# First hand-synchronised kernel: masked cross-attention plus 4-bit Hadamard/ternary FFN, pipelined over five engines

A Trainium2 kernel in raw Bass, reviewed for correctness before it was run.

## The reference

~~~python
import numpy as np
import jax
import jax.numpy as jnp
def _softmax(x, axis=-1):
    return jax.nn.softmax(x, axis=axis)
def _gelu(x):
    return jax.nn.gelu(x, approximate=True)
def _silu(x):
    return jax.nn.silu(x)
def _sigmoid(x):
    return jax.nn.sigmoid(x)
def _layernorm(x, axis=-1, eps=1e-05):
    m = jnp.mean(x, axis=axis, keepdims=True)
    v = jnp.var(x, axis=axis, keepdims=True)
    return (x - m) / jnp.sqrt(v + eps)
def _scatter_add(tgt, idx, src, axis=0):
    return tgt.at[idx].add(src)
def _segment_sum(src, seg, n):
    return jax.ops.segment_sum(src, seg, n)
kernel_name = 'mk_xattn_ffn_d1_seqx_r2_9a7529'
def setup_inputs(seed: int=0):
    np.random.seed(seed)
    _w = jnp.asarray
    def _rec_inputs():
        import jax
        import jax.numpy as jnp
        _rk = jax.random.key(seed)
        x = -0.0003929 + 0.9999 * jax.random.normal(jax.random.fold_in(_rk, 1), (4, 1024, 512), jnp.float32)
        _lenS = 1024 - jax.random.randint(jax.random.fold_in(_rk, 7), (4,), 0, max(1, 1024 // 4) + 1, jnp.int32)
        _lenS2 = 1024 - jax.random.randint(jax.random.fold_in(_rk, 8), (4,), 0, max(1, 1024 // 4) + 1, jnp.int32)
        _ctx_1024P = jax.random.normal(jax.random.fold_in(_rk, 11), (4, 16, 512), jnp.float32)
        _ctx_1024c = jax.random.dirichlet(jax.random.fold_in(_rk, 511), 0.3 * jnp.ones((16,), jnp.float32), (4, 1024))
        _ctx_1024t = jnp.einsum('bsk,bkd->bsd', _ctx_1024c, _ctx_1024P)
        _ctx_1024t = _ctx_1024t * jax.lax.rsqrt(jnp.mean(jnp.square(_ctx_1024t)) + 1e-12) * 0.953939
        ctx_1024 = 2.81802e-05 + 1.00001 * (_ctx_1024t + 0.3 * jax.random.normal(jax.random.fold_in(_rk, 611), (4, 1024, 512), jnp.float32))
        return (x, ctx_1024)
    x, ctx_1024 = _rec_inputs()
    def _L0_xattn_setup():
        import jax, jax.numpy as jnp
        import numpy as np
        B, L, D = (4, 2048, 512)
        key = jax.random.key(seed)
        k1, k2 = jax.random.split(key)
        Q = jax.random.normal(k1, (B, L, D), dtype=jnp.float32)
        K = jax.random.normal(k2, (B, L, D), dtype=jnp.float32)
        return {'Q': Q, 'K': K}
    _L0_xattn_all = _L0_xattn_setup()
    _L0_xattn_in = {k: v for k, v in _L0_xattn_all.items() if k in ()}
    del _L0_xattn_all
    def _L0_ffn_setup():
        import jax, jax.numpy as jnp
        import numpy as np
        IN_FEATURES = 512
        ACT_BITS = 4
        def _hadamard(size: int) -> np.ndarray:
            h = np.array([[1.0]], dtype=np.float64)
            while h.shape[0] < size:
                h = np.block([[h, h], [h, -h]])
            return (h / np.sqrt(size)).astype(np.float32)
        def _quantize_activations(x, bits=ACT_BITS):
            pos = 2 ** (bits - 1) - 1
            neg = 2 ** (bits - 1)
            scale = jnp.clip(jnp.max(jnp.abs(jax.lax.stop_gradient(x)), axis=-1, keepdims=True), 1e-05) / pos
            q = jnp.clip(jnp.round(x / scale), -neg, pos) * scale
            return x + jax.lax.stop_gradient(q - x)
        def _ternary_quantize_ste(w):
            scale = jnp.clip(jnp.mean(jnp.abs(jax.lax.stop_gradient(w)), axis=1, keepdims=True), 1e-05)
            n = w / scale
            tern = jnp.where(n > 0.5, 1.0, jnp.where(n < -0.5, -1.0, 0.0))
            q = tern * scale
            return w + jax.lax.stop_gradient(q - w)
        key = jax.random.key(seed)
        k1, k2 = jax.random.split(key)
        x = jax.random.normal(k1, (8, 4096, IN_FEATURES), dtype=jnp.float32)
        bound = 1.0 / np.sqrt(IN_FEATURES)
        weight = jax.random.uniform(k2, (512, IN_FEATURES), dtype=jnp.float32, minval=-bound, maxval=bound)
        return {'x': x, 'weight': weight}
    _L0_ffn_all = _L0_ffn_setup()
    _L0_ffn_in = {k: v for k, v in _L0_ffn_all.items() if k in ('weight',)}
    del _L0_ffn_all
    return {'x': x, 'ctx_1024': ctx_1024, 'L0_ffn_weight': _L0_ffn_in['weight']}
def reference(x, ctx_1024, L0_ffn_weight):
    import jax
    import jax.numpy as jnp
    def _L0_xattn_ref(Q, K):
        import jax, jax.numpy as jnp
        import numpy as np
        B, L, D = (4, 2048, 512)
        scores = jnp.einsum('btd,bsd->bts', K, K)
        Lq = Q.shape[1]
        mask = jnp.tril(jnp.ones((Lq, Lq), dtype=scores.dtype))
        scores = scores * mask[None, :, :]
        Q_proj = jnp.einsum('bts,bsd->btd', scores, Q)
        return Q + Q_proj
    def _L0_ffn_ref(x, weight):
        import jax, jax.numpy as jnp
        import numpy as np
        IN_FEATURES = 512
        ACT_BITS = 4
        def _hadamard(size: int) -> np.ndarray:
            h = np.array([[1.0]], dtype=np.float64)
            while h.shape[0] < size:
                h = np.block([[h, h], [h, -h]])
            return (h / np.sqrt(size)).astype(np.float32)
        def _quantize_activations(x, bits=ACT_BITS):
            pos = 2 ** (bits - 1) - 1
            neg = 2 ** (bits - 1)
            scale = jnp.clip(jnp.max(jnp.abs(jax.lax.stop_gradient(x)), axis=-1, keepdims=True), 1e-05) / pos
            q = jnp.clip(jnp.round(x / scale), -neg, pos) * scale
            return x + jax.lax.stop_gradient(q - x)
        def _ternary_quantize_ste(w):
            scale = jnp.clip(jnp.mean(jnp.abs(jax.lax.stop_gradient(w)), axis=1, keepdims=True), 1e-05)
            n = w / scale
            tern = jnp.where(n > 0.5, 1.0, jnp.where(n < -0.5, -1.0, 0.0))
            q = tern * scale
            return w + jax.lax.stop_gradient(q - w)
        H = jnp.asarray(_hadamard(IN_FEATURES))
        xh = x @ H
        xq = _quantize_activations(xh)
        wq = _ternary_quantize_ste(weight)
        return jnp.einsum('bsi,oi->bso', xq, wq)
    x = x + _L0_xattn_ref(_layernorm(x, axis=-1), ctx_1024)
    x = x + _L0_ffn_ref(_layernorm(x, axis=-1), L0_ffn_weight)
    return x
_drawn_inputs = setup_inputs
def setup_inputs(seed=0):
    import zlib
    import numpy as np
    out = dict(_drawn_inputs(seed))
    spreads = {}
    factors = {'L0_ffn_weight': 200.0}
    for name, (base, spread) in spreads.items():
        noise = np.random.default_rng([zlib.crc32(name.encode()), seed]).standard_normal(out[name].shape)
        drawn = base * np.exp(spread * noise) if base else spread * noise
        out[name] = jnp.asarray(drawn.astype(out[name].dtype))
    for name, factor in factors.items():
        out[name] = (out[name] * factor).astype(out[name].dtype)
    return out
~~~

## The kernel

A first version; none has passed the check yet.

The kernel keeps one batch resident and computes causal K·Kᵀ scores applied to LayerNorm(x), then the Hadamard, 4-bit activation and ternary-weight FFN, with residuals. Scores, values and the Hadamard input are split into F32R high and low parts so that fast matmuls keep near-fp32 accuracy, and an identity matmul on the diagonal tile folds in the `Q +` term. Every engine runs a ten-slot schedule per batch in its own `Fori`, ordered by monotone semaphores. The next batch's K transposes and first score tiles are worked off in the current batch's slots.

~~~python
from contextlib import ExitStack
import concourse.bass as bass
from concourse import mybir
ALU = mybir.AluOpType
ACT = mybir.ActivationFunctionType
AX_X = mybir.AxisListType.X
F32 = mybir.dt.float32
F32R = mybir.dt.float32r
BF16 = mybir.dt.bfloat16
P = 128
B, L, D = 4, 1024, 512
NT = L // P
NC = D // P
HALF = L // 2
HT = NT // 2
EPS = 1e-5
QPOS, QNEG = 7.0, -8.0
QMIN = 1e-5
ROUND = 1.5 * 2.0**23
CONSTS = 3 * 16
ITEMS = [("kt", j) for j in range(NT)] + [("s0", j) for j in range(HT)] + [("s1", j) for j in range(NT)]
NI = len(ITEMS)
EARLY = NT + HT + 1
SLOTS = NT + 2
OWN = list(range(EARLY, NI))
FRONT_A = [[(0, OWN[2 * s])] for s in range(HT)] + [[(1, 2 * s)] for s in range(HT)] \
    + [[(1, NT)], [(1, NT + 2), (1, NT + 3)]]
FRONT_B = [[(0, k) for k in OWN[2 * s + 1:2 * s + 2]] for s in range(HT)] + [[(1, 2 * s + 1)] for s in range(HT)] \
    + [[(1, NT + 1)], [(1, NT + 4)]]
def score_span(kind, j):
    low, high = (0, HALF) if kind == "s0" else (HALF, L)
    return max(low, P * j), high
def score_base(kind, j):
    return sum(score_span(kind, i)[1] - score_span(kind, i)[0] for i in range(j))
def has_diagonal(kind, j):
    return kind != "kt" and score_span(kind, j)[0] == P * j
def diagonals_before(b, k):
    return NT * b + sum(has_diagonal(*ITEMS[i]) for i in range(k))
def build(nc, x_in, ctx_in, w_in, ident_in, had_in, mask_in, out):
    with ExitStack() as stack:
        def sb(name, shape, dt=F32):
            return stack.enter_context(nc.sbuf_tensor(name, shape, dt))
        def sem(name):
            return stack.enter_context(nc.semaphore(name))
        def bank(name):
            return stack.enter_context(nc.psum_tensor(name, [P, D], F32))
        ps_item = [bank(f"ps_item{i}") for i in range(2)]
        ps_att = [bank(f"ps_att{i}") for i in range(2)]
        ps_ut = bank("ps_ut")
        ps_had = bank("ps_had")
        ps_qt = bank("ps_qt")
        ps_ffn = bank("ps_ffn")
        ident = sb("ident", [P, P])
        ident_r = sb("ident_r", [P, P], F32R)
        had = sb("had", [P, P])
        had_r = sb("had_r", [P, P], F32R)
        mask = sb("mask", [P, P])
        mean_scales = sb("mean_scales", [P, 2])
        minus_half = sb("minus_half", [P, 1])
        round_up = sb("round_up", [P, 1])
        round_down = sb("round_down", [P, 1])
        eps = sb("eps", [P, 2])
        ones = sb("ones", [P, P])
        w_raw = sb("w_raw", [P, NC, D])
        w_abs = sb("w_abs", [P, NC])
        w_scale = sb("w_scale", [P, NC])
        w_thr = sb("w_thr", [P, NC])
        w_nthr = sb("w_nthr", [P, NC])
        w_tern = sb("w_tern", [P, NC, D])
        w_diag = sb("w_diag", [P, NC, P])
        w_t = sb("w_t", [P, NC, D], BF16)
        w_row = sb("w_row", [P, D])
        k_raw = sb("k_raw", [P, NT, D])
        kt_hi = sb("kt_hi", [P, NC, L], F32R)
        kt_lo = sb("kt_lo", [P, NC, L], F32R)
        x_raw = sb("x_raw", [P, NT, D])
        q_hi = sb("q_hi", [P, NT, D], F32R)
        q_lo = sb("q_lo", [P, NT, D], F32R)
        n_half = {"s0": score_base("s0", HT), "s1": score_base("s1", NT)}
        a_hi = {h: sb(f"a_hi_{h}", [P, n], F32R) for h, n in n_half.items()}
        a_lo = {h: sb(f"a_lo_{h}", [P, n], F32R) for h, n in n_half.items()}
        q_full = sb("q_full", [P, 2, D])
        z = sb("z", [P, 4, D])
        pairs = sb("pairs", [P, 2, NC, P])
        u = sb("u", [P, 2, NC, P])
        ut_hi = sb("ut_hi", [P, D], F32R)
        ut_lo = sb("ut_lo", [P, D], F32R)
        junk = sb("junk", [P, D])
        v = sb("v", [P, D])
        qt = sb("qt", [P, NC, P], BF16)
        y = sb("y", [P, 4, D])
        bn = sb("bn", [P, NT, 6])
        mv = sb("mv", [P, NT, 2])
        var_eps = sb("var_eps", [P, NT])
        rstd = sb("rstd", [P, NT])
        z_sum = sb("z_sum", [P, NT])
        z_mean = sb("z_mean", [P, NT, 2])
        z_sq = sb("z_sq", [P, NT])
        z_sq_eps = sb("z_sq_eps", [P, NT])
        z_rstd = sb("z_rstd", [P, NT])
        h_max = sb("h_max", [P, NT])
        h_top = sb("h_top", [P, NT])
        h_inv = sb("h_inv", [P, NT])
        q_inv = sb("q_inv", [P, NT])
        q_scale = sb("q_scale", [P, NT])
        const_in = sem("const_in")
        weight_in = sem("weight_in")
        k_in = [sem(f"k_in{j}") for j in range(NT)]
        x_in_sem = [sem(f"x_in{j}") for j in range(NT)]
        stored = [sem(f"stored{i}") for i in range(4)]
        item_done = sem("item_done")
        att_done = sem("att_done")
        ut_done = sem("ut_done")
        had_done = sem("had_done")
        qt_done = sem("qt_done")
        ffn_done = sem("ffn_done")
        wt_done = sem("wt_done")
        item_hi = sem("item_hi")
        q_hi_done = sem("q_hi_done")
        sq_done = sem("sq_done")
        ut_hi_done = sem("ut_hi_done")
        v_done = sem("v_done")
        qt_copied = sem("qt_copied")
        wt_copied = sem("wt_copied")
        dve_const = sem("dve_const")
        masked = sem("masked")
        item_lo = sem("item_lo")
        bn_done = sem("bn_done")
        mv_done = sem("mv_done")
        q_done = sem("q_done")
        z_done = sem("z_done")
        z_mean_done = sem("z_mean_done")
        u0_done = sem("u0_done")
        ut_lo_done = sem("ut_lo_done")
        max_done = sem("max_done")
        top_done = sem("top_done")
        inv_done = sem("inv_done")
        q_inv_done = sem("q_inv_done")
        clipped = sem("clipped")
        y_scaled = sem("y_scaled")
        w_step = sem("w_step")
        pool_const = sem("pool_const")
        var_eps_done = sem("var_eps_done")
        rstd_done = sem("rstd_done")
        q_lo_done = sem("q_lo_done")
        pairs_done = sem("pairs_done")
        u_done = sem("u_done")
        z_eps_done = sem("z_eps_done")
        z_rstd_done = sem("z_rstd_done")
        y_done = sem("y_done")
        k_rows = ctx_in.rearrange("b (j p) d -> p (b j) d", p=P)
        x_rows = x_in.rearrange("b (j p) d -> p (b j) d", p=P)
        out_rows = out.rearrange("b (j p) d -> p (b j) d", p=P)
        def f32(ap):
            return ap.bitcast(F32)
        def item_parts(k):
            kind, j = ITEMS[k]
            ps = ps_item[k % 2]
            if kind == "kt":
                rows = slice(P * j, P * j + P)
                return ps[:].rearrange("p (c t) -> p c t", c=NC), kt_hi[:, :, rows], kt_lo[:, :, rows]
            first, end = score_span(kind, j)
            at = score_base(kind, j)
            cols = slice(at, at + end - first)
            return ps[:, 0:end - first], a_hi[kind][:, cols], a_lo[kind][:, cols]
        block = stack.enter_context(nc.Block())
        @block.sync
        def _(sp):
            def load_k(b, j):
                sp.dma_start(k_raw[:, j:j + 1, :], k_rows[:, bass.ds(NT * b + j, 1), :]).then_inc(k_in[j], 16)
            def load_x(b, j):
                sp.dma_start(x_raw[:, j:j + 1, :], x_rows[:, bass.ds(NT * b + j, 1), :]).then_inc(x_in_sem[j], 16)
            def batch(b, last):
                for s in range(SLOTS):
                    if not last and s < HT:
                        for j in (2 * s, 2 * s + 1):
                            sp.wait_ge(item_done, NI * b + j + 1)
                            load_k(b + 1, j)
                    if not last and s < NT:
                        sp.wait_ge(z_done, NT * b + s + 1)
                        load_x(b + 1, s)
                    if s >= 2:
                        i = s - 2
                        sp.wait_ge(y_done, NT * b + i + 1)
                        sp.dma_start(out_rows[:, bass.ds(NT * b + i, 1), :], y[:, i % 4:i % 4 + 1, :]).then_inc(
                            stored[i % 4], 16)
            sp.dma_start(ident[:], ident_in).then_inc(const_in, 16)
            load_k(0, 0)
            load_k(0, 1)
            load_x(0, 0)
            sp.dma_start(had[:], had_in).then_inc(const_in, 16)
            sp.dma_start(mask[:], mask_in).then_inc(const_in, 16)
            for j in range(2, NT):
                load_k(0, j)
            sp.dma_start(w_raw[:], w_in.rearrange("(k p) i -> p k i", p=P)).then_inc(weight_in, 16)
            for j in range(1, NT):
                load_x(0, j)
            with sp.Fori(0, B - 1) as b:
                batch(b, False)
            batch(B - 1, True)
            for i in range(4):
                sp.wait_ge(stored[i], 16 * B * NT // 4)
        @block.tensor
        def _(pe):
            def item(b, k):
                kind, j = ITEMS[k]
                ps = ps_item[k % 2]
                if not (isinstance(b, int) and b == 0 and k < 2):
                    pe.wait_ge(item_lo, NI * b + k - 1)
                if kind == "kt":
                    pe.wait_ge(k_in[j], 16 * b + 16)
                    for c in range(NC):
                        last = nc.tensor.transpose(ps[:, P * c:P * c + P], k_raw[:, j, P * c:P * c + P], ident[:])
                    last.then_inc(item_done, 1)
                    return
                first, end = score_span(kind, j)
                pe.wait_ge(item_lo, NI * b + (HT if kind == "s0" else NT))
                n = end - first
                steps = [(c, l, r) for l, r in ((kt_hi, kt_hi), (kt_hi, kt_lo), (kt_lo, kt_hi)) for c in range(NC)]
                for n_step, (c, l, r) in enumerate(steps):
                    last = nc.tensor.matmul(ps[:, 0:n], l[:, c, P * j:P * j + P], r[:, c, first:end],
                                            start=(n_step == 0), stop=(n_step == len(steps) - 1 and first != P * j))
                if first == P * j:
                    last = nc.tensor.matmul(ps[:, 0:P], ident_r[:], ident_r[:], start=False, stop=True)
                last.then_inc(item_done, 1)
            def attention(b, i):
                kind = "s0" if i < HT else "s1"
                pe.wait_ge(item_lo, NI * b + ITEMS.index((kind, i)) + 1)
                pe.wait_ge(q_lo_done, NT * b + i + 1)
                pe.wait_ge(q_hi_done, NT * b + i + 1)
                n = 0
                for j in range(i + 1):
                    at = score_base(kind, j) + P * i - score_span(kind, j)[0]
                    for l, r in ((a_hi, q_hi), (a_hi, q_lo), (a_lo, q_hi)):
                        last = nc.tensor.matmul(ps_att[i % 2][:], l[kind][:, at:at + P], r[:, j, :],
                                                start=(n == 0), stop=(n == 3 * i + 2))
                        n += 1
                last.then_inc(att_done, 1)
            def transpose_u(b, i):
                pe.wait_ge(u_done, NT * b + i + 1)
                pe.wait_ge(u0_done, NT * b + i + 1)
                for c in range(NC):
                    last = nc.tensor.transpose(ps_ut[:, P * c:P * c + P], u[:, i % 2, c, :], ident[:])
                last.then_inc(ut_done, 1)
            def hadamard(b, i):
                pe.wait_ge(ut_lo_done, NT * b + i + 1)
                for c in range(NC):
                    cols = slice(P * c, P * c + P)
                    nc.tensor.matmul(ps_had[:, cols], ut_hi[:, cols], had_r[:], start=True, stop=False)
                    last = nc.tensor.matmul(ps_had[:, cols], ut_lo[:, cols], had_r[:], start=False, stop=True)
                last.then_inc(had_done, 1)
            def transpose_q(b, i):
                pe.wait_ge(clipped, NT * b + i + 1)
                for c in range(NC):
                    last = nc.tensor.transpose(ps_qt[:, P * c:P * c + P], v[:, P * c:P * c + P], ident[:])
                last.then_inc(qt_done, 1)
            def ffn(b, i):
                pe.wait_ge(qt_copied, NT * b + i + 1)
                pe.wait_ge(y_scaled, NT * b + i)
                for c in range(NC):
                    last = nc.tensor.matmul(ps_ffn[:], qt[:, c, :], w_t[:, c, :], start=(c == 0), stop=(c == NC - 1))
                last.then_inc(ffn_done, 1)
            def batch(b, last):
                for s in range(SLOTS):
                    for off, k in FRONT_A[s]:
                        if not (last and off):
                            item(b + off, k)
                    if s < NT:
                        attention(b, s)
                    if 1 <= s <= NT:
                        transpose_u(b, s - 1)
                    if s >= 2:
                        transpose_q(b, s - 2)
                    for off, k in FRONT_B[s]:
                        if not (last and off):
                            item(b + off, k)
                    if s >= 2:
                        ffn(b, s - 2)
                    if 1 <= s <= NT:
                        hadamard(b, s - 1)
            pe.wait_ge(const_in, CONSTS)
            for k in range(NT):
                item(0, k)
            pe.wait_ge(dve_const, 2)
            for k in range(NT, EARLY):
                item(0, k)
            for c in range(NC):
                pe.wait_ge(w_step, 3 * NC + 4)
                if c >= 2:
                    pe.wait_ge(wt_copied, c - 1)
                for k in range(NC):
                    last = nc.tensor.transpose(ps_att[c % 2][:, P * k:P * k + P], w_tern[:, k, P * c:P * c + P], ident[:])
                last.then_inc(wt_done, 1)
            for k in range(NC):
                last = nc.tensor.matmul(ps_ffn[:, P * k:P * k + P], ones[:], w_diag[:, k, :], start=True, stop=True)
            last.then_inc(wt_done, 1)
            pe.wait_ge(wt_copied, NC)
            with pe.Fori(0, B - 1) as b:
                batch(b, False)
            batch(B - 1, True)
        @block.scalar
        def _(act):
            def item(b, k):
                ps, hi, _ = item_parts(k)
                if has_diagonal(*ITEMS[k]):
                    act.wait_ge(masked, diagonals_before(b, k) + 1)
                else:
                    act.wait_ge(item_done, NI * b + k + 1)
                nc.scalar.copy(hi, ps).then_inc(item_hi, 1)
            def values_hi(b, i):
                act.wait_ge(q_done, NT * b + i + 1)
                nc.scalar.copy(q_hi[:, i, :], q_full[:, i % 2, :]).then_inc(q_hi_done, 1)
            def square(b, i):
                act.wait_ge(z_mean_done, NT * b + i + 1)
                nc.scalar.activation(junk[:], z[:, i % 4, :], ACT.Square, bias=z_mean[:, i, 0:1],
                                     accum_out=z_sq[:, i:i + 1]).then_inc(sq_done, 1)
            def split_u(b, i):
                act.wait_ge(ut_done, NT * b + i + 1)
                nc.scalar.copy(ut_hi[:], ps_ut[:]).then_inc(ut_hi_done, 1)
            def quantise(b, i):
                act.wait_ge(q_inv_done, NT * b + i + 1)
                nc.scalar.activation(v[:], ps_had[:], ACT.Identity, bias=round_up[:],
                                     scale=q_inv[:, i:i + 1]).then_inc(v_done, 1)
            def copy_qt(b, i):
                act.wait_ge(qt_done, NT * b + i + 1)
                nc.scalar.activation(qt[:], ps_qt[:].rearrange("p (c t) -> p c t", c=NC), ACT.Identity,
                                     bias=round_down[:]).then_inc(qt_copied, 1)
            def batch(b, last):
                for s in range(SLOTS):
                    for off, k in FRONT_A[s]:
                        if not (last and off):
                            item(b + off, k)
                    if s >= 2:
                        quantise(b, s - 2)
                    if 1 <= s <= NT:
                        split_u(b, s - 1)
                    if s < NT:
                        square(b, s)
                    if s >= 2:
                        copy_qt(b, s - 2)
                    for off, k in FRONT_B[s]:
                        if not (last and off):
                            item(b + off, k)
                    if s < NT - 1:
                        values_hi(b, s + 1)
                    if s == NT and not last:
                        values_hi(b + 1, 0)
            for k in range(NT):
                item(0, k)
            values_hi(0, 0)
            for k in range(NT, EARLY):
                item(0, k)
            for c in range(NC):
                act.wait_ge(wt_done, c + 1)
                nc.scalar.copy(w_t[:, c, :], ps_att[c % 2][:]).then_inc(wt_copied, 1)
            act.wait_ge(pool_const, 5)
            with act.Fori(0, B - 1) as b:
                batch(b, False)
            batch(B - 1, True)
        @block.vector
        def _(dve):
            def item(b, k):
                ps, hi, lo = item_parts(k)
                if has_diagonal(*ITEMS[k]):
                    dve.wait_ge(item_done, NI * b + k + 1)
                    nc.vector.tensor_tensor(ps[:, 0:P], ps[:, 0:P], mask[:], ALU.mult).then_inc(masked, 1)
                dve.wait_ge(item_hi, NI * b + k + 1)
                nc.vector.tensor_tensor(lo, ps, f32(hi), ALU.subtract).then_inc(item_lo, 1)
            def statistics(b, i):
                dve.wait_ge(x_in_sem[i], 16 * b + 16)
                nc.vector.bn_stats(bn[:, i, :], x_raw[:, i, :])
            def mean_variance(i):
                nc.vector.bn_aggr(mv[:, i, :], bn[:, i, :]).then_inc(mv_done, 1)
            def values(b, i):
                dve.wait_ge(rstd_done, NT * b + i + 1)
                nc.vector.tensor_scalar(q_full[:, i % 2, :], x_raw[:, i, :], mv[:, i, 0:1], rstd[:, i:i + 1],
                                        ALU.subtract, ALU.mult).then_inc(q_done, 1)
            def residual(b, i):
                dve.wait_ge(att_done, NT * b + i + 1)
                nc.vector.scalar_tensor_tensor(out=z[:, i % 4, :], in0=ps_att[i % 2][:], scalar=1.0, in1=x_raw[:, i, :],
                                               op0=ALU.mult, op1=ALU.add,
                                               accum_out=z_sum[:, i:i + 1]).then_inc(z_done, 1)
                dve.wait_ge(z_done, NT * b + i + 1)
                nc.vector.tensor_scalar(z_mean[:, i, :], mean_scales[:], z_sum[:, i:i + 1], None,
                                        ALU.mult).then_inc(z_mean_done, 1)
            def first_chunk(b, i):
                dve.wait_ge(pairs_done, 2 * (NT * b + i) + 1)
                dve.wait_ge(z_mean_done, NT * b + i + 1)
                nc.vector.scalar_tensor_tensor(out=u[:, i % 2, 0, :], in0=pairs[:, i % 2, 0, :],
                                               scalar=z_mean[:, i, 1:2], in1=pairs[:, i % 2, 1, :],
                                               op0=ALU.subtract, op1=ALU.add).then_inc(u0_done, 1)
            def split_u(b, i):
                dve.wait_ge(ut_hi_done, NT * b + i + 1)
                nc.vector.tensor_tensor(ut_lo[:], ps_ut[:], f32(ut_hi[:]), ALU.subtract).then_inc(ut_lo_done, 1)
            def row_scale(b, i):
                at = slice(i, i + 1)
                dve.wait_ge(had_done, NT * b + i + 1)
                nc.vector.tensor_reduce(h_max[:, at], ps_had[:], AX_X, ALU.max,
                                        apply_absolute_value=True).then_inc(max_done, 1)
                dve.wait_ge(max_done, NT * b + i + 1)
                dve.wait_ge(z_rstd_done, NT * b + i + 1)
                nc.vector.tensor_scalar(h_top[:, at], h_max[:, at], z_rstd[:, at], QMIN, ALU.mult,
                                        ALU.max).then_inc(top_done, 1)
                dve.wait_ge(top_done, NT * b + i + 1)
                nc.vector.reciprocal(h_inv[:, at], h_top[:, at]).then_inc(inv_done, 1)
                nc.vector.tensor_scalar(q_scale[:, at], h_top[:, at], 1.0 / QPOS, None, ALU.mult)
                dve.wait_ge(inv_done, NT * b + i + 1)
                nc.vector.tensor_scalar(q_inv[:, at], h_inv[:, at], z_rstd[:, at], QPOS, ALU.mult,
                                        ALU.mult).then_inc(q_inv_done, 1)
            def clip(b, i):
                dve.wait_ge(v_done, NT * b + i + 1)
                nc.vector.tensor_scalar(v[:], v[:], ROUND + QNEG, ROUND + QPOS, ALU.max, ALU.min).then_inc(clipped, 1)
            def scale_ffn(b, i):
                dve.wait_ge(ffn_done, NT * b + i + 1)
                dve.wait_ge(stored[i % 4], 16 * (2 * b + i // 4))
                nc.vector.scalar_tensor_tensor(out=y[:, i % 4, :], in0=ps_ffn[:], scalar=q_scale[:, i:i + 1],
                                               in1=w_row[:], op0=ALU.mult, op1=ALU.mult).then_inc(y_scaled, 1)
            def batch(b, last):
                for s in range(SLOTS):
                    for off, k in FRONT_A[s]:
                        if not (last and off):
                            item(b + off, k)
                    if s >= 2:
                        clip(b, s - 2)
                    if s < NT - 1:
                        statistics(b, s + 1)
                    if s == NT - 1 and not last:
                        statistics(b + 1, 0)
                    if s < NT:
                        residual(b, s)
                    if s < NT - 1 or (s == NT - 1 and not last):
                        mean_variance((s + 1) % NT)
                    if 1 <= s <= NT:
                        split_u(b, s - 1)
                    if s < NT:
                        first_chunk(b, s)
                    if s < NT - 1:
                        values(b, s + 1)
                    if s == NT and not last:
                        values(b + 1, 0)
                    for off, k in FRONT_B[s]:
                        if not (last and off):
                            item(b + off, k)
                    if s >= 2:
                        scale_ffn(b, s - 2)
                    if 1 <= s <= NT:
                        row_scale(b, s - 1)
            nc.vector.memset(mean_scales[:, 0:1], -1.0 / D)
            nc.vector.memset(mean_scales[:, 1:2], NC / D)
            nc.vector.memset(ones[:], 1.0)
            dve.wait_ge(const_in, CONSTS)
            nc.vector.tensor_copy(ident_r[:], ident[:]).then_inc(dve_const, 1)
            nc.vector.tensor_copy(had_r[:], had[:]).then_inc(dve_const, 1)
            for k in range(HT):
                item(0, k)
            dve.wait_ge(x_in_sem[0], 16)
            nc.vector.bn_stats(bn[:, 0, :], x_raw[:, 0, :]).then_inc(bn_done, 1)
            dve.wait_ge(bn_done, 1)
            mean_variance(0)
            for k in range(HT, NT):
                item(0, k)
            values(0, 0)
            for k in range(NT, EARLY):
                item(0, k)
            dve.wait_ge(weight_in, 16)
            nc.vector.tensor_reduce(w_abs[:], w_raw[:], AX_X, ALU.add, apply_absolute_value=True).then_inc(w_step, 1)
            dve.wait_ge(w_step, 1)
            nc.vector.tensor_scalar(w_scale[:], w_abs[:], 1.0 / D, QMIN, ALU.mult, ALU.max).then_inc(w_step, 1)
            dve.wait_ge(w_step, 2)
            for k in range(NC):
                nc.vector.tensor_scalar(w_diag[:, k, :], ident[:], w_scale[:, k:k + 1], None, ALU.mult).then_inc(w_step, 1)
            nc.vector.tensor_scalar(w_thr[:], w_scale[:], 0.5, None, ALU.mult).then_inc(w_step, 1)
            nc.vector.tensor_scalar(w_nthr[:], w_scale[:], -0.5, None, ALU.mult).then_inc(w_step, 1)
            dve.wait_ge(w_step, NC + 4)
            for k in range(NC):
                nc.vector.tensor_scalar(w_tern[:, k, :], w_raw[:, k, :], w_nthr[:, k:k + 1], None,
                                        ALU.is_lt).then_inc(w_step, 1)
            for k in range(NC):
                dve.wait_ge(w_step, NC + 5 + k)
                nc.vector.scalar_tensor_tensor(out=w_tern[:, k, :], in0=w_raw[:, k, :], scalar=w_thr[:, k:k + 1],
                                               in1=w_tern[:, k, :], op0=ALU.is_gt, op1=ALU.subtract).then_inc(w_step, 1)
            dve.wait_ge(wt_done, NC + 1)
            nc.vector.tensor_copy(w_row[:], ps_ffn[:]).then_inc(w_step, 1)
            with dve.Fori(0, B - 1) as b:
                batch(b, False)
            batch(B - 1, True)
        @block.gpsimd
        def _(pool):
            def norm(b, i):
                at = slice(i, i + 1)
                pool.wait_ge(mv_done, NT * b + i + 1)
                nc.gpsimd.tensor_tensor(var_eps[:, at], mv[:, i, 1:2], eps[:, 0:1], ALU.add).then_inc(var_eps_done, 1)
                pool.wait_ge(var_eps_done, NT * b + i + 1)
                nc.gpsimd.tensor_tensor(rstd[:, at], var_eps[:, at], minus_half[:], ALU.pow).then_inc(rstd_done, 1)
            def values_lo(b, i):
                pool.wait_ge(q_hi_done, NT * b + i + 1)
                nc.gpsimd.tensor_tensor(q_lo[:, i, :], q_full[:, i % 2, :], f32(q_hi[:, i, :]),
                                        ALU.subtract).then_inc(q_lo_done, 1)
            def butterflies(b, i):
                r = i % 2
                pool.wait_ge(z_done, NT * b + i + 1)
                lower, upper = z[:, i % 4, 0:2 * P], z[:, i % 4, 2 * P:4 * P]
                p = pairs[:, r, :, :].rearrange("p c t -> p (c t)")
                nc.gpsimd.tensor_tensor(p[:, 0:2 * P], lower, upper, ALU.add).then_inc(pairs_done, 1)
                nc.gpsimd.tensor_tensor(p[:, 2 * P:4 * P], lower, upper, ALU.subtract).then_inc(pairs_done, 1)
                pool.wait_ge(pairs_done, 2 * (NT * b + i) + 2)
                nc.gpsimd.tensor_tensor(u[:, r, 2, :], pairs[:, r, 2, :], pairs[:, r, 3, :], ALU.add)
                both = pairs[:, r, :, :].rearrange("p (g h) t -> p g h t", h=2)
                to = u[:, r, :, :].rearrange("p (g h) t -> p g h t", h=2)
                nc.gpsimd.tensor_tensor(to[:, :, 1, :], both[:, :, 0, :], both[:, :, 1, :], ALU.subtract).then_inc(u_done, 1)
            def norm_z(b, i):
                at = slice(i, i + 1)
                pool.wait_ge(sq_done, NT * b + i + 1)
                nc.gpsimd.tensor_tensor(z_sq_eps[:, at], z_sq[:, at], eps[:, 1:2], ALU.add).then_inc(z_eps_done, 1)
                pool.wait_ge(z_eps_done, NT * b + i + 1)
                nc.gpsimd.tensor_tensor(z_rstd[:, at], z_sq_eps[:, at], minus_half[:], ALU.pow).then_inc(z_rstd_done, 1)
            def add_z(b, i):
                pool.wait_ge(y_scaled, NT * b + i + 1)
                nc.gpsimd.tensor_tensor(y[:, i % 4, :], y[:, i % 4, :], z[:, i % 4, :], ALU.add).then_inc(y_done, 1)
            def batch(b, last):
                for s in range(SLOTS):
                    if s < NT - 1:
                        norm(b, s + 1)
                    if s == NT and not last:
                        norm(b + 1, 0)
                    if s < NT:
                        butterflies(b, s)
                        norm_z(b, s)
                    if s < NT - 1:
                        values_lo(b, s + 1)
                    if s == NT and not last:
                        values_lo(b + 1, 0)
                    if s >= 2:
                        add_z(b, s - 2)
            nc.gpsimd.memset(minus_half[:], -0.5).then_inc(pool_const, 1)
            nc.gpsimd.memset(round_up[:], ROUND).then_inc(pool_const, 1)
            nc.gpsimd.memset(round_down[:], -ROUND).then_inc(pool_const, 1)
            nc.gpsimd.memset(eps[:, 0:1], EPS).then_inc(pool_const, 1)
            nc.gpsimd.memset(eps[:, 1:2], D * EPS).then_inc(pool_const, 1)
            pool.wait_ge(pool_const, 5)
            norm(0, 0)
            values_lo(0, 0)
            with pool.Fori(0, B - 1) as b:
                batch(b, False)
            batch(B - 1, True)
def kernel(x, ctx_1024, L0_ffn_weight):
    import numpy as np
    import concourse.bacc as bacc
    from concourse import mybir as mb
    from concourse.bass_utils import run_bass_kernel_spmd
    had = np.ones((1, 1), np.float32)
    while had.shape[0] < P:
        had = np.block([[had, had], [had, -had]])
    arrays = {
        "x_dram": np.ascontiguousarray(x),
        "ctx_dram": np.ascontiguousarray(ctx_1024),
        "weight_dram": np.ascontiguousarray(L0_ffn_weight),
        "ident_dram": np.eye(P, dtype=np.float32),
        "had_dram": np.ascontiguousarray(had, dtype=np.float32),
        "mask_dram": np.triu(np.ones((P, P), np.float32)),
    }
    nc = bacc.Bacc("TRN2", target_bir_lowering=False, num_devices=1)
    args = [nc.dram_tensor(n, a.shape, mb.dt.from_np(a.dtype), kind="ExternalInput").ap() for n, a in arrays.items()]
    out = nc.dram_tensor("out_dram", (B, L, D), mb.dt.float32, kind="ExternalOutput").ap()
    build(nc, *args, out)
    r = run_bass_kernel_spmd(nc, [arrays], core_ids=[0])
    return r.results[0]["out_dram"]
~~~

## The check

The check is the build for the chip, then a run in the instruction-level simulator with its race detector on. The run must end, and the outputs must be finite and agree with the reference within bounds. The ways it can end:

A. it passes
B. a data race: two accesses to the same memory (SBUF, PSUM or DRAM) that nothing orders, a PSUM bank conflict among them
C. a semaphore race: a wait that different increments can meet, or an increment or clear that is not ordered with a wait and can change what the wait sees
D. deadlock or hang: instructions wait on each other for ever, whether the build finds the cycle, the simulator stops, or the run times out
E. NaN or inf turns up in an output or on the way
F. wrong values: finite, but they differ from the reference by more than the check allows
G. a read of memory that was never written or still holds another tile's data, or an access out of bounds
H. the build refuses the kernel: no space, an operand or instruction that the hardware rules do not allow, or a check of the builder such as low-precision accumulation
I. the chip stops the program with an error

## The review, before the run

**Item order and counts.** `NI` = 20 and `EARLY` = 13. `FRONT_A` and `FRONT_B` interleave to 13..19, then 0..12 of the next batch, in index order on PE, ACT and DVE. Bank `ps_item[k % 2]` is reused after `item_lo >= NI * b + k - 1`, which is item k-2. NI is even, so parity survives the batch edge. There are 4+4 = 8 diagonals per batch, matching `NT * b` in `diagonals_before`.

**PSUM.** Exactly eight banks are allocated.
- `ps_item`: PE, DVE mask, ACT copy, DVE subtract, chained by `item_done`, `masked`, `item_hi`, `item_lo`. Safe.
- `ps_att`: attention(i+2) needs `q_lo_done`, hence DVE values(i+2), issued after residual(i). Safe.
- `ps_ut`: transpose_u(i+1) waits `u0_done`; first_chunk(i+1) follows split_u(i) on DVE, which waited for ACT. Safe.
- `ps_had`: hadamard(i+1) waits `ut_lo_done`; in that DVE slot clip(i) comes first and waits `v_done(i)`, so ACT's read is over. Safe.
- `ps_qt`: the chain `clipped(i+1)`, `v_done(i+1)` lies behind ACT copy_qt(i). Safe.
- `ps_ffn`: `y_scaled >= NT * b + i`. The prologue read into `w_row` precedes the first clip on DVE. Safe.

**SBUF reuse.**
- `z` has four slots: residual(i+4) depends on values_lo(i+4) in Pool slot i+3, after add_z(i) in slot i+2. This also holds at the batch edge.
- `q_full`: `rstd_done(i+2)` comes after values_lo(i) on Pool.
- `q_hi`/`q_lo` tile 0 of b+1: values(b+1,0) follows residual(b,7), so all attention of b has finished.
- `kt_*` is rewritten from slot 4; the last score item of b is in slot 3. `a_*` s0 is rewritten from slot 8, and s1 in slot 9.
- `v`, `qt`, `ut_hi`, `pairs` and `u` are each closed by a PE or DVE program-order step before the releasing semaphore.
- `y`: `stored[i % 4] >= 16 * (2 * b + i // 4)` equals the earlier stores to that slot, so one DMA at most is in flight per semaphore. `k_in` and `x_in_sem` behave likewise. `const_in` is shared by three DMAs but only waited for at its full 48.

**Same-engine dependences.** The Vector page warns that the pipeline drain does not make a same-engine read-after-write safe. `bn_stats` in the loop has no increment, but `z_done` from the later residual is waited for before `bn_aggr`. `q_scale` is covered by the later `q_inv_done`, `v_done` chain. Pool's `u[:, r, 2, :]` is covered by the next instruction's `u_done`. All three rely on in-order completion within an engine.

**Prologue.** `w_step` runs 1, 2, 6, 8, 12, 16, 17; the waits 1, 2, 8, 9+k and 16 match. `wt_done` reaches 5. No cycle: ACT values_hi(0,0) needs DVE values(0,0), which needs only items 0..7 and Pool's norm.

**Loop deadlock.** Walking one slot, DVE residual needs only PE attention. Pool norm(s+1) needs mean_variance, issued right after residual. DVE row_scale needs hadamard(s-1), and PE ffn needs copy_qt and the previous row's `y_scaled`. Slots 8 and 9 show no cycle.

**Space.** About 201,400 bytes per partition, against the roughly 208 KiB the SBUF page gives as usable. 62 semaphores.

**Numerics.** H₅₁₂ = H₄⊗H₁₂₈ matches the butterflies, and four times the mean is removed from chunk 0 only. `z_rstd` = (D·var + D·eps)^-0.5 includes 1/√512. Rounding by 1.5·2²³ has unit ulp, and the clip bounds are exact. Three-term hi/lo products lose only lo·lo. A few rounding flips move an output by about 2 on rows in the hundreds or thousands. The mask is triu on transposed scores, which is right. Identity is added before the mask and survives it.

**Least trust.** Builder acceptance: `ALU.pow` in a GpSimd `tensor_tensor` and `accum_out` on `scalar_tensor_tensor`; and, apart from the builder, the diagonal score group closed by a narrower `ps[:, 0:P]` matmul with `stop=True`. By the PSUM page the stop flag has no effect on hardware, and the accumulation bits for those columns are already set. After that comes the detector's view of increments that cover earlier instructions.

A 62%, B 9%, C 3%, D 4%, E 2%, F 8%, G 2%, H 9%, I 1%.

Forecast: A.

## The result

The version passed the check.

## Why

The run passed. No earlier try or ablation is shown, so the reasons below come from the code, and every broken variant named is **not run**.

**Score banks.** `ps = ps_item[k % 2]` is chosen by `k` alone inside `Fori`. PE waits `pe.wait_ge(item_lo, NI * b + k - 1)`, which means item k-2 has been fully drained.
- With `NI` = 20 the parity carries over the batch edge: item 19 uses bank 1 and the next item 0 uses bank 0.
- An odd `NI` would put two neighbouring items in one bank while the wait covers only the one before them. Unless some other wait covered it, PE could then write under the ACT copy or the DVE subtract.

**z slots.** `z` holds four rows.
- Its last reader, `add_z(b, i)`, stands in Pool slot i+2.
- `residual(b, i+4)` waits for attention i+4, which waits `q_lo_done`. That comes from `values_lo(b, i+4)` in Pool slot i+3, after `add_z(i)` in program order.
- With three slots the gate would be `values_lo(b, i+3)` in slot i+2. It stands before `add_z` in that slot, so `residual` could overwrite a row still being read.

**Attention banks.** `attention(b, i+2)` needs `q_lo_done`, hence `q_hi_done` and `q_done` for row i+2. DVE issues `values` for that row in slot i+1, after `residual(b, i)` has read the bank.

**Hadamard bank.** `hadamard(b, i+1)` waits `ut_lo_done`.
- DVE's `split_u` for that row follows `clip(b, i)`, which waits `v_done`, so ACT's read of `ps_had` is over.
- Each chunk opens with `start=True` and closes in the next matmul. Issuing all four high parts before the low parts would let later starts clear earlier chunks' accumulation bits, and those chunks' high sums would be overwritten.

**Output slots.** `dve.wait_ge(stored[i % 4], 16 * (2 * b + i // 4))` counts exactly the earlier stores from that slot: two per batch, plus one once i reaches 4. Without `i // 4`, row 4 could overwrite row 0 while it is being stored.

**Unincremented writers.** In the loop `bn_stats`, the `q_scale` write and Pool's `u[:, r, 2, :]` carry no increment of their own.
- `bn_aggr` stands after a wait on `z_done`, which a later DVE instruction raises.
- `q_scale` is followed by the incremented `q_inv` write. `scale_ffn` reads it only after waits that depend on `q_inv_done`.
- The third chunk of `u` is followed by the instruction that raises `u_done`.

The pass shows the check accepted this cover by later increments.

**Numerics.** The three-term products leave out the low-by-low product; how much of the low parts F32R keeps is not shown. `round_up` adds 1.5·2²³, where the spacing is 1, so the addition itself rounds. The clip bounds and the bf16 integers are exact. The mean is removed as 4·mean from chunk 0 only, because it cancels in the other three. `D * EPS` with a sum of squares folds in 1/√512.

**Builder questions.** `ALU.pow` on GpSimd and `accum_out` on `scalar_tensor_tensor` were accepted; the narrower closing matmul `ps[:, 0:P]`, not a builder question, passed in the run.

**Not settled.** The pass does not give the error margin, how many quantisation steps differ from the reference, or which of several redundant waits is needed.

## On a chip

A simulator pass leaves open how F32R rounding, the GpSimd power and rounding by a large constant come out on silicon, where values near a half step could fall to a different quantised level. It also leaves open whether completions on a chip keep the engine order that the unincremented writers rely on. This rests on the code; no chip run is shown.

## The review in hindsight

The forecast was right. What decided it was following each buffer to the next write and naming the program-order step that releases it. An example is "residual(i+4) depends on values_lo(i+4) in Pool slot i+3, after add_z(i) in slot i+2", a chain with only one slot of margin.

The counts hold on recount: `NI` parity, eight diagonals per batch, `w_step` at 1, 2, 6, 8, 12, 16, 17, 62 semaphores, and about 201,400 bytes per partition. The place it trusted least, builder acceptance, was reasonable, since the code alone could not close it; the run did.

Two weak spots remain. The line that `v`, `qt`, `ut_hi`, `pairs` and `u` are "each closed by a PE or DVE program-order step" names no step. For `v` it is `transpose_q(i)` standing before `hadamard(i+1)` in the PE slot, whose `had_done` gates the next `q_inv_done`. The per-row columns such as `z_sq` and `z_rstd`, reused every batch, were not discussed, though the same chains cover them.

## What to carry to other kernels

In a hand-synchronised pipeline, find for each buffer its last reader on each engine and the next writer's gating wait, and count in which slot each stands; the margin may be a single slot. When a bank is picked by a static index inside a runtime loop, check that the number of items per trip is a multiple of the number of banks. When a semaphore counts reuse across trips, recompute its target for the first trip, a middle trip and the trip edge.
